# A change to a kernel

A Trainium2 kernel in raw Bass. Each change is traced through the code before it is run; then its result is given, and at the end why.

## The inputs

From the reference program:

~~~python
kernel_name = 'mk_decoder_preln_d1_seqx_r4_0ad0e3'
~~~

The reference program's inputs, by name, type and shape:

~~~text
x: float32 [8, 512, 256]
ctx_512: float32 [8, 512, 128]
L0_attn_W_qkv: float32 [768, 256]
L0_attn_b_qkv: float32 [768]
L0_attn_W_out: float32 [256, 256]
L0_attn_b_out: float32 [256]
L0_xattn_Wk: float32 [256, 256]
L0_xattn_bk: float32 [256]
L0_xattn_Wq: float32 [256, 256]
L0_xattn_bq: float32 [256]
L0_xattn_Wv: float32 [256, 256]
L0_xattn_bv: float32 [256]
L0_xattn_Wck: float32 [128, 256]
L0_xattn_bck: float32 [256]
L0_xattn_Wcq: float32 [256, 256]
L0_xattn_bcq: float32 [256]
L0_xattn_Wcv: float32 [128, 256]
L0_xattn_bcv: float32 [256]
L0_xattn_Wp: float32 [256, 256]
L0_xattn_bp: float32 [256]
L0_ffn_Wg: float32 [256, 16]
L0_ffn_w1: float32 [16, 256, 1024]
L0_ffn_w2: float32 [16, 1024, 256]
~~~

## The kernel

This version passes the check below. Parts that the changes do not touch are left out, as marked.

~~~python
from contextlib import ExitStack
import numpy as np
import concourse.bass as bass
from concourse import mybir
F32 = mybir.dt.float32
F16 = mybir.dt.float16
BF16 = mybir.dt.bfloat16
U32 = mybir.dt.uint32
ALU = mybir.AluOpType
ACT = mybir.ActivationFunctionType
AX_X = mybir.AxisListType.X
P = 128
NB, T, D, DC = 8, 512, 256, 128
H, HD = 16, 16
TT = T // P
FT = D // P
GH = 4
NG = H // GH
SLOTS = NG * TT * 2
S_UNITS = H * TT
LEAD = 12
E, CAP, F = 16, NB * T // 16, 1024
FF = F // P
STACK = 96
MROWS = STACK + 2
MSCALE = 1024.0
SM_SCALE = HD ** -0.5
P_RING = 4
# ... lines 29 to 36 stand in the diff
    def at(self, sem, k=0):
        return self.base[sem] + self.i * self.stride.get(sem, 0) + k if self.stride.get(sem, 0) \
            else self.base[sem] + k
    def batch(self, ahead=0):
        n = self.n + ahead
        if n < NB:
            return n + self.dn * self.i if self.dn else n
        b = (n - NB) // 2
        return b + (self.dn // 2) * self.i if self.dn else b
    def counts(self):
        c, run, prep, had = {}, self.kind is not None, self.nxt, self.prev is not None
# ... lines 48 to 58 left out
            c[s] = int(had)
        c["recip_stored"] = 16 * int(had)
# ... lines 61 to 79 stand in the diff
        c["zT_out"] = 2 * rt
        c["route_dve"] = ROUTE_STEPS * rt
        c["route_exp"] = c["onehot_out"] = c["index_out"] = rt
        c["scattered"] = 16 * TT * rt
# ... lines 84 to 131 stand in the diff
        cycle = {}
        for b in bodies:
# ... lines 134 to 152 left out
def need(eng, sem, value):
    if not isinstance(value, int) or value > 0:
        eng.wait_ge(sem, value)
def build(nc, a):
    blocks, total = plan()
    ctx = ExitStack()
    with ctx:
        def sb(name, shape, dt):
            return ctx.enter_context(nc.sbuf_tensor(name, shape, dt))
        def sem(name):
            return ctx.enter_context(nc.semaphore(name))
        parts_dram = nc.dram_tensor("parts_scratch", [2, 2, 2, D, T], F16).ap()
# ... lines 165 to 168 left out
        psK = ctx.enter_context(nc.psum_tensor("psK", [P, 2, 2, T], F32))
        psO = ctx.enter_context(nc.psum_tensor("psO", [P, T], F32))
        psM = ctx.enter_context(nc.psum_tensor("psM", [P, T], F32))
        X = sb("X", [P, NB, TT * D], F32)
        stack = sb("stack", [P, 2, 2, H * T], F16)
        probs = sb("probs", [P, P_RING, 2, T], F32)
        V = sb("V", [P, 2, TT, H * 2 * HD], F32)
        parts = sb("parts", [P, 2, FT, 2, T], F16)
        xn = sb("xn", [P, TT, D], F32)
        xT = sb("xT", [P, FT, T], F32)
        U = sb("U", [P, 2, T], F32)
# ... lines 180 to 185 left out
        wx = sb("wx", [P, 4, FT, D], F32)
# ... lines 187 to 190 left out
        rope_cs = shared[:, 0:1024].rearrange("p (s t) -> p s t", s=2)
        rope_x = shared[:, 1024:2048].rearrange("p (s t) -> p s t", s=2)
        rope_c = shared[:, 2048:2560]
        rope_s = shared[:, 2560:3072]
        wqkv = shared[:, 3072:4608].rearrange("p (k n) -> p k n", k=FT)
        attn_b = shared[:, 0:1024].rearrange("p (f t) -> p f t", f=FT)
        ctx_sb = shared[:, 1024:1536].rearrange("p (t c) -> p t c", t=TT)
        ctxT = shared[:, 1536:2048]
        zT = shared[:, 2048:3072].rearrange("p (f t) -> p f t", f=FT)
# ... lines 200 to 209 stand in the diff
        ident_h = sb("ident_h", [P, P], F16)
        negmax = sb("negmax", [P, 2, S_UNITS // NG], F32)
# ... lines 212 to 236 left out
        x0_in, x_in, w_in, w1_in0, cst_in = (sem(n) for n in ("x0_in", "x_in", "w_in", "w1_in0", "cst_in"))
        zeroed, rows_zero, stack_set0, stack_set1, cst_set, v_ones, misc_set = (
# ... lines 239 to 251 left out
        def stack_of(parity, q_or_k):
            return stack[:, parity, q_or_k, :].rearrange("p (h t) -> p h t", h=H)
# ... lines 254 to 259 left out
        def _(sp):
# ... lines 261 to 265 left out
            for j, name in enumerate(("A_bq", "A_bk", "L0_xattn_bq", "L0_xattn_bk", "L0_xattn_bcq", "L0_xattn_bck")):
                src = a["L0_attn_b_qkv"][D * j:D * (j + 1)] if j < 2 else a[name]
                with nc.allow_non_contiguous_dma("a bias per feature, once"):
                    sp.dma_start(bias_qk[:, j, :], src.rearrange("(f p) -> p f", p=P)).then_inc(w1_in0, 16)
            for j, src in enumerate((a["L0_attn_b_qkv"][2 * D:3 * D], a["L0_xattn_bv"], a["L0_xattn_bcv"])):
                sp.dma_start(bias_v[:, j, :], src.rearrange("(o n) -> o n", o=1).to_broadcast([P, D])).then_inc(w1_in0, 16)
            for j, src in enumerate((a["L0_attn_b_out"], a["L0_xattn_bp"])):
                sp.dma_start(bias_o[:, j, :], src.rearrange("(o n) -> o n", o=1).to_broadcast([P, D])).then_inc(w1_in0, 16)
            for n in range(1, NB):
                sp.dma_start(X[:, n, :].rearrange("p (t d) -> p t d", t=TT),
                             a["x"][n].rearrange("(t p) d -> p t d", p=P)).then_inc(x_in, 16)
            sp.dma_start(wo1[:, :, :], a["W_out_T"].rearrange("(k p) n -> p k n", p=P)).then_inc(w_in, 16)
            for j, name in enumerate(("L0_xattn_Wq", "L0_xattn_Wk", "L0_xattn_Wv", "L0_xattn_Wcq")):
                sp.dma_start(wx[:, j, :, :], a[name].rearrange("(k p) n -> p k n", p=P)).then_inc(w_in, 16)
            sp.dma_start(wc[:, 0, :], a["L0_xattn_Wck"]).then_inc(w_in, 16)
            sp.dma_start(wc[:, 1, :], a["L0_xattn_Wcv"]).then_inc(w_in, 16)
            sp.dma_start(wp[:, :, :], a["L0_xattn_Wp"].rearrange("(k p) n -> p k n", p=P)).then_inc(w_in, 16)
            sp.dma_start(wg[:, :, :], a["L0_ffn_Wg"].rearrange("(k p) n -> p k n", p=P)).then_inc(w_in, 16)
            sp.wait_ge(zeroed, 1)
            for j in range(2):
                sp.dma_start(rows_dram.rearrange("(j p r) d -> j p (r d)", j=2, p=P)[j],
# ... lines 287 to 299 stand in the diff
                        prev = g == NG - 1 and b.prev and t == 1
                        if not (mine or prev):
                            continue
                        k = (1 if b.prev else 0) + g + 1 if mine else 1
                        sp.wait_ge(s["av_out"], b.at("av_out", k))
                        if mine and g == 0:
                            need(sp, s["attn_out"], b.at("attn_out", int(b.prev is not None)))
                        for i in range(GH):
                            h = GH * g + i
                            sp.dma_start(packed[HD * (h % 8):HD * (h % 8 + 1), h // 8, :],
# ... lines 310 to 316 stand in the diff
                        for ft in range(FT):
# ... lines 318 to 338 stand in the diff
                            sp.dma_start(w2_sb[c], a["L0_ffn_w2"][c].rearrange("(k p) m -> p k m", p=P)).then_inc(w2_in[c], 16)
            sp.wait_ge(s["scattered"], total["scattered"])
# ... lines 341 to 362 left out
            for n in range(NB):
                sp.wait_ge(got_used, n * TT + TT)
                sp.dma_start(a["out"][n].rearrange("(t p) d -> p t d", p=P),
                             X[:, n, :].rearrange("p (t d) -> p t d", t=TT)).then_inc(out_stored, 16)
            sp.wait_ge(out_stored, 16 * NB)
        @block.tensor
        def _(pe):
            pe.wait_ge(cst_set, 7)
            pe.wait_ge(w1_in0, 16 * 13)
            for b in stretches(pe, blocks):
# ... lines 373 to 383 stand in the diff
                            pe.wait_ge(s["stack_in"], b.at("stack_in", 128))
                        need(pe, s["max_done"], b.at("max_done", k - 1))
                        n = (qt + 1) * P if kind == "B" else T
                        out = psS[:, u % 2, 0:n]
                        mm = nc.tensor.matmul(out, stack_of(par, 0)[0:STACK, h, qt * P:(qt + 1) * P],
                                              stack_of(par, 1)[0:STACK, h, 0:n], start=True, stop=kind != "B",
                                              skip_group_check=kind == "B")
                        if kind == "B":
# ... lines 392 to 397 stand in the diff
                            pe.wait_ge(s[f"negmax_in_{g % 2}"], b.at(f"negmax_in_{g % 2}", (0, 32, 32, 64)[g]))
                        need(pe, s["exp_done"], b.at("exp_done", t - 1))
                        q0 = q_from(b.kind, kt)
                        for i in range(2):
                            h = GH * g + 2 * hp + i
                            mm = nc.tensor.matmul(psK[:, t % 2, i, q0:T],
# ... lines 404 to 406 left out
                            if b.kind == "B":
                                mm = nc.tensor.matmul(psK[:, t % 2, i, q0:q0 + P], ident_bf, mask_k, start=False,
                                                      stop=True, skip_group_check=True)
                        mm.then_inc(s["scores_k"], 1)
                    if t % 2 and (b.kind if t > 1 else b.prev):
                        mine = t > 1
# ... lines 413 to 421 left out
                        for i in range(GH):
                            mm = nc.tensor.matmul(psO[32 * i:32 * i + 32, q0:T], v_of(par)[:, kt, GH * g + i, :],
# ... lines 424 to 429 stand in the diff
                        freed = b.freed(idx - 1)
# ... lines 431 to 437 stand in the diff
                        elif name == "ctxT":
                            pe.wait_ge(s["ctx_in"], b.at("ctx_in", 16))
                            for tt in range(TT):
                                mm = nc.tensor.transpose(psM[:, tt * P:(tt + 1) * P], ctx_sb[:, tt, :], ident)
# ... lines 442 to 463 stand in the diff
                                out = psM[:, i * D:(i + 1) * D]
                                if b.nxt == "C":
                                    mm = nc.tensor.matmul(out, ctxT[:, tt * P:(tt + 1) * P], wc[:, 1, :], start=True, stop=True)
                                    continue
                                for k in range(FT):
                                    w = wqkv[:, k, 2 * D:3 * D] if b.nxt == "A" else wx[:, 2, k, :]
                                    mm = nc.tensor.matmul(out, xT[:, k, tt * P:(tt + 1) * P], w, start=k == 0, stop=k == FT - 1)
                        elif name == "negmax":
# ... lines 472 to 474 left out
                            for qt in range(TT):
                                mm = nc.tensor.transpose(mrow_ps[0:2 * GH, qt * P:(qt + 1) * P],
                                                         mparts[:, qt, :, :].rearrange("p s h -> p (s h)"), ident_h[:, :])
                        elif name == "out":
# ... lines 479 to 482 left out
                            for i in range(2):
                                tt = 2 * j + i
                                for k in range(FT):
                                    mm = nc.tensor.matmul(psM[:, i * D:(i + 1) * D], attn[:, k, tt * P:(tt + 1) * P],
                                                          w[:, k, :], start=k == 0, stop=k == FT - 1)
                        elif name == "logits":
                            pe.wait_ge(s["zT_out"], b.at("zT_out", 2))
                            for tt in range(TT):
                                for k in range(FT):
                                    mm = nc.tensor.matmul(psM[:, tt * E:(tt + 1) * E], zT[:, k, tt * P:(tt + 1) * P],
# ... lines 493 to 551 left out
        def _(act):
            act.wait_ge(rows_zero, 32)
            act.wait_ge(w1_in0, 16 * 13)
            for b in stretches(act, blocks):
                np_ = 1 - b.parity
                jobs = b.jobs()
                for t in range(SLOTS):
                    if b.kind:
# ... lines 560 to 562 left out
                        if t >= 4:
                            need(act, s["av_done"], b.at("av_done", k))
                        elif b.prev:
# ... lines 566 to 571 stand in the diff
                            if name == "xT":
                                need(act, s["v_out"], b.at("v_out"))
                                nc.scalar.copy(xT[:, j, :], psM[:, :]).then_inc(s["xT_out"], 1)
                            elif name == "zT":
                                nc.scalar.copy(zT[:, j, :], psM[:, :]).then_inc(s["zT_out"], 1)
                            elif name == "ctxT":
# ... lines 578 to 585 stand in the diff
                                else:
                                    if j == 0:
                                        need(act, s["parts_stored"], b.at("parts_stored"))
                                    nc.scalar.activation(parts[:, qk, ft, 0, :], psM[:, :], ACT.Identity, bias=bias
                                                         ).then_inc(s["hi_out"], 1)
                            else:
# ... lines 592 to 594 left out
                                if b.kind:
                                    before = {1: (0, 0), 2: (1, 32), 3: (0, 32), 0: (1, 64)}[g]
                                    need(act, s[f"negmax_in_{before[0]}"], b.at(f"negmax_in_{before[0]}", before[1]))
                                nc.scalar.copy(mrows[:, :], psM[0:2 * GH, 0:T // 2].bitcast(F16)
                                               ).then_inc(s["negmax_rows"], 1)
                                act.wait_ge(s["negmax_rows"], b.at("negmax_rows", k))
                                par = b.parity if j else np_
# ... lines 602 to 608 stand in the diff
                            nc.scalar.copy(parts[:, j % 2, j // 2, 0, :], rope_s).then_inc(s["hi_out"], 1)
                        if name == "logits" and slot == t:
                            act.wait_ge(s["route_dve"], b.at("route_dve", 2))
                            nc.scalar.activation(rt[:, 1, :], rt[:, 0, :], ACT.Exp).then_inc(s["route_exp"], 1)
            def out_rows(e, c):
                act.wait_ge(rowsT_done, e + 1)
                need(act, hid_done, e * 4 - 4)
                nc.scalar.copy(rowsT[c].rearrange("p m s -> p (m s)"), psR[c]).then_inc(rowsT_out, 1)
            def out_y(e, c, stored):
                act.wait_ge(y_done, e + 1)
                need(act, eo_stored[c], stored)
                nc.scalar.copy(eo_sb[c].rearrange("p s m -> p (s m)"), psY[c]).then_inc(y_out, 1)
# ... lines 621 to 634 left out
        def _(dve):
            nc.vector.memset(probs[:, :, :, :], 0.0).then_inc(zeroed, 1)
            nc.vector.memset(minus_half[:, :], -0.5).then_inc(misc_set, 1)
            nc.vector.memset(filled[:, :], 0.0).then_inc(misc_set, 1)
# ... lines 639 to 645 stand in the diff
                             ).then_inc(cst_set, 1)
            dve.wait_ge(cst_set, 7)
            nc.vector.memset(stack[64:96, 0, :, :], 0.0).then_inc(stack_set0, 1)
# ... lines 649 to 657 stand in the diff
                    nc.vector.tensor_tensor(lnt[:, 0, :], mean_e, mean_o, ALU.add)
                    nc.vector.tensor_tensor(lnt[:, 1, :], mean_e, mean_o, ALU.subtract)
                    nc.vector.tensor_tensor(lnt[:, 2, :], ss_e, ss_o, ALU.add).then_inc(s["ln_step"], 1)
                    dve.wait_ge(s["ln_step"], b.at("ln_step", 3 * k - 2))
                    nc.vector.tensor_tensor(lnt[:, 3, :], lnt[:, 1, :], lnt[:, 1, :], ALU.mult).then_inc(s["ln_step"], 1)
                    nc.vector.tensor_scalar(lnt[:, 5, :], lnt[:, 0, :], 0.5, None, ALU.mult)
                    dve.wait_ge(s["ln_step"], b.at("ln_step", 3 * k - 1))
                    nc.vector.scalar_tensor_tensor(out=lnt[:, 4, :], in0=lnt[:, 3, :], scalar=D / 4.0, in1=lnt[:, 2, :],
                                                   op0=ALU.mult, op1=ALU.add).then_inc(s["ln_step"], 1)
# ... lines 667 to 687 stand in the diff
                        kind = has_s(b, later)
                        if not kind:
# ... lines 690 to 697 left out
                    if (b.kind and t in (4, 12, 20)) or (b.nxt and t == 28):
                        g = (t // 8 + 1) % NG
                        k = t // 8 + 1 if b.kind else 1
                        done = 2 * (t - 4) + 8 if b.kind else 16
                        view = negmax[:, g % 2, :].rearrange("p (h q) -> p q h", h=GH)
                        dve.wait_ge(s["max_done"], b.at("max_done", done))
                        need(dve, s["negmax_rows"], b.at("negmax_rows", k - 1))
                        nc.vector.tensor_scalar(mparts[:, :, 0, :], view, 1.0 / MSCALE, None, ALU.mult
                                                ).then_inc(s["negmax_hi"], 1)
                        dve.wait_ge(s["negmax_hi"], b.at("negmax_hi", k))
# ... lines 708 to 758 stand in the diff
                                tt = 2 * j + i
# ... lines 760 to 764 left out
                        elif name == "out":
                            dve.wait_ge(s["jobs_done"], done)
# ... lines 767 to 774 stand in the diff
                            dve.wait_ge(s["route_dve"], b.at("route_dve", k))
                        def wide(j):
                            return rt[:, j, :].rearrange("p (t e) -> p t e", e=E)
                        def over(j):
# ... lines 779 to 790 stand in the diff
                            chain(nc.vector.tensor_tensor(wide(2), wide(1), over(2), ALU.mult), 5)
                            chain(nc.vector.tensor_reduce(rs[:, 3, :], wide(2), AX_X, ALU.max), 6)
                            chain(nc.vector.tensor_tensor(wide(3), wide(2), over(3), ALU.is_ge), 7)
                            chain(nc.vector.scalar_tensor_tensor(out=rt[:, 4, :], in0=rt[:, 3, :], scalar=-1000.0,
                                                                 in1=expert_no, op0=ALU.mult, op1=ALU.add), 8)
# ... lines 796 to 802 stand in the diff
                            chain(nc.vector.tensor_tensor(filled[:, :], psM[:, TT * E:(TT + 1) * E], filled[:, :], ALU.add), 12)
                            chain(nc.vector.tensor_tensor(wide(1), wide(0), wide(5), ALU.mult), 13)
# ... lines 805 to 829 left out
            for n in range(NB):
                dve.wait_ge(got_in[n % P_RING], 16 * TT * (n // P_RING + 1))
                for tt in range(TT):
                    xs = X[:, n, tt * D:(tt + 1) * D]
# ... lines 834 to 837 left out
        def _(pool):
            pool.wait_ge(misc_set, 2)
            pool.wait_ge(w1_in0, 16 * 13)
            def rstd_of(b, k):
                need(pool, s["ln_var"], b.at("ln_var", k))
# ... lines 843 to 858 stand in the diff
                        pool.wait_ge(s["packed_1"], b.at("packed_1", 128))
                        if b.prev == "C":
# ... lines 861 to 865 left out
                        else:
                            dst = attn[:, :, :] if b.prev == "A" else attn_b
# ... lines 868 to 884 stand in the diff
                        pool.wait_ge(s["index_out"], b.at("index_out", 1))
                        for tt in range(TT):
# ... lines 887 to 890 left out
            for c in range(2):
                pool.wait_ge(eo_stored[c], 16 * (E // 2))
            for n in range(NB):
                if n >= P_RING:
                    pool.wait_ge(got_used, TT * (n - P_RING + 1))
                for tt in range(TT):
                    nc.gpsimd.indirect_dma_start(
                        out=got[:, n % P_RING, tt * D:(tt + 1) * D], out_offset=None, in_=expert_dram[:, :],
                        in_offset=bass.IndirectOffsetOnAxis(ap=gather_from[:, n, tt:tt + 1], axis=0)
                    ).then_inc(got_in[n % P_RING], 16)
# ... lines 901 to 919 stand in the diff
    import concourse.bacc as _bacc
# ... lines 921 to 923 left out
    consts, rope = _constants()
# ... lines 925 to 940 left out
~~~

## The check

Each version is built for the chip and then run in the instruction-level simulator with its race detector on. The run must end, and the outputs must be finite and agree with the reference within bounds. A version can fail by a data race, a semaphore race, a deadlock, NaN or inf, wrong values, a read of memory that it has not written, or a refusal by the build. The simulator fills memory that was never written with NaN and refuses most reads of bytes that still belong to an earlier tile.

## Change 1, to the kernel above

~~~diff
--- before.py
+++ after.py
@@ -29,8 +29,9 @@
 NEG = -1e30
 LN_EPS = 1e-5
 class Body:
-    def __init__(self, kind, prev, nxt, parity, n, dn=0, route=False):
-        self.kind, self.prev, self.nxt, self.parity, self.route = kind, prev, nxt, parity, route
+    def __init__(self, kind, prev, nxt, nx2, n, dn=0, route=False):
+        self.kind, self.prev, self.nxt, self.nx2, self.route = kind, prev, nxt, nx2, route
+        self.parity = n % 2
         self.fin = prev if prev in ("A", "C") else None
         self.n, self.dn = n, dn
         self.base, self.stride, self.i = {}, {}, 0
@@ -61,19 +62,20 @@
         c["recip_in"] = 16 * FT * int(had)
         c["attn_mul"] = int(self.prev == "C")
         c["jobs_done"] = len(self.jobs())
-        ln = int(prep in ("A", "B"))
+        ln = int(self.nx2 in ("A", "B"))
         rt = int(self.route)
         c["bn_done"] = c["ln_var"] = c["ln_rstd"] = c["ln_out"] = ln + rt
         c["ln_step"] = 3 * (ln + rt)
         c["x_bias"] = ln
         c["xT_out"] = 2 * ln
-        c["ctx_in"] = 16 * int(prep == "C")
-        c["ctxT_out"] = int(prep == "C")
-        rope = 4 * int(prep == "A")
+        c["ctx_in"] = 16 * int(self.nx2 == "C")
+        c["ctxT_out"] = int(self.nx2 == "C")
+        rope = 4 * int(self.nx2 == "A")
         for s in ("rope_in", "rope_cos", "rope_sin", "rope_out"):
             c[s] = rope
-        c["hi_out"] = c["lo_out"] = 4 if prep else 0
-        c["parts_stored"] = 64 if prep else 0
+        c["swap_in"] = 32 * rope
+        c["hi_out"] = c["lo_out"] = 4 if self.nx2 else 0
+        c["parts_stored"] = 64 if self.nx2 else 0
         c["stack_in"] = 128 if prep else 0
         c["v_out"] = 4 if prep else 0
         c["x_out"] = 2 if self.fin else 0
@@ -84,48 +86,46 @@
         return c
     def jobs(self):
         out = []
-        if self.nxt == "A":
-            out += [(2, "xT", 0), (3, "xT", 1), (4, "proj", 0), (5, "proj", 1), (6, "rope", 0), (7, "rope", 1),
-                    (8, "proj", 2), (9, "proj", 3), (10, "rope", 2), (11, "rope", 3), (14, "v", 0), (15, "v", 1)]
-        if self.nxt == "B":
-            out += [(2, "xT", 0), (3, "xT", 1)]
-        if self.nxt == "C":
-            out += [(2, "ctxT", 0)]
-        if self.nxt in ("B", "C"):
-            out += [(4, "proj", 0), (5, "proj", 1), (6, "proj", 2), (7, "proj", 3), (9, "v", 0), (10, "v", 1)]
+        if self.nxt:
+            out += [(2, "v", 0), (4, "v", 1), (29, "negmax", 0)]
         if self.kind:
             out += [(5, "negmax", 1), (13, "negmax", 2), (21, "negmax", 3)]
-        if self.nxt:
-            out += [(29, "negmax", 0)]
+        if self.nx2 in ("A", "B"):
+            out += [(7, "xT", 0), (9, "xT", 1), (11, "proj", 0), (14, "proj", 1), (17, "proj", 2), (20, "proj", 3)]
+        if self.nx2 == "C":
+            out += [(7, "ctxT", 0), (9, "proj", 0), (11, "proj", 1), (14, "proj", 2), (17, "proj", 3)]
         if self.fin:
-            out += [(16, "out", 0), (17, "out", 1)]
+            out += [(23, "out", 0), (25, "out", 1)]
         if self.route:
-            out += [(22, "zT", 0), (23, "zT", 1), (24, "logits", 0), (27, "count", 0)]
+            out += [(19, "zT", 0), (20, "zT", 1), (22, "logits", 0), (25, "count", 0)]
         return sorted(out, key=lambda j: j[0])
     def freed(self, idx):
         if idx < 0:
-            return ("negmax_rows" if self.nxt or self.kind else "route_dve"), 0
+            return ("rope_in" if self.n < 0 else "negmax_rows" if self.kind else "route_dve"), 0
         _, name, j = self.jobs()[idx]
         if name == "proj":
-            return ("rope_in" if self.nxt == "A" else "lo_out"), j + 1
+            return ("rope_in" if self.nx2 == "A" else "lo_out"), j + 1
         if name == "negmax":
             return "negmax_rows", (j if j else 4) if self.kind else 1
         return {"xT": ("xT_out", j + 1), "ctxT": ("ctxT_out", 1), "zT": ("zT_out", j + 1), "v": ("v_out", 2 * j + 2),
-                "rope": ("rope_sin", j + 1), "out": ("x_out", j + 1), "logits": ("route_dve", 2),
+                "out": ("x_out", j + 1), "logits": ("route_dve", 2),
                 "count": ("route_dve", 12)}[name]
 ROUTE_STEPS = 20
 def plan():
     blocks = [
-        (1, [Body(None, None, "A", 1, -1)]),
-        (1, [Body("A", None, "A", 0, 0)]),
-        (3, [Body("A", "A", "A", 1, 1, 2), Body("A", "A", "A", 0, 2, 2)]),
-        (1, [Body("A", "A", "B", 1, 7)]),
-        (1, [Body("B", "A", "C", 0, 8)]),
-        (1, [Body("C", "B", "B", 1, 9)]),
-        (6, [Body("B", "C", "C", 0, 10, 2), Body("C", "B", "B", 1, 11, 2, route=True)]),
-        (1, [Body("B", "C", "C", 0, 22)]),
-        (1, [Body("C", "B", None, 1, 23, route=True)]),
-        (1, [Body(None, "C", None, 0, 24, route=True)]),
+        (1, [Body(None, None, None, "A", -2)]),
+        (1, [Body(None, None, "A", "A", -1)]),
+        (1, [Body("A", None, "A", "A", 0)]),
+        (2, [Body("A", "A", "A", "A", 1, 2), Body("A", "A", "A", "A", 2, 2)]),
+        (1, [Body("A", "A", "A", "A", 5)]),
+        (1, [Body("A", "A", "A", "B", 6)]),
+        (1, [Body("A", "A", "B", "C", 7)]),
+        (1, [Body("B", "A", "C", "B", 8)]),
+        (1, [Body("C", "B", "B", "C", 9)]),
+        (6, [Body("B", "C", "C", "B", 10, 2), Body("C", "B", "B", "C", 11, 2, route=True)]),
+        (1, [Body("B", "C", "C", None, 22)]),
+        (1, [Body("C", "B", None, None, 23, route=True)]),
+        (1, [Body(None, "C", None, None, 24, route=True)]),
     ]
     total = {}
     for times, bodies in blocks:
@@ -200,10 +200,9 @@
         bias_v = sb("bias_v", [P, 3, D], F32)
         bias_o = sb("bias_o", [P, 2, D], F32)
         bias_qk = sb("bias_qk", [P, 6, FT], F32)
-        consts = sb("consts", [P, 5 * P + TT * E], F32)
+        consts = sb("consts", [P, 4 * P + TT * E], F32)
         ident = consts[:, 0:P]
-        rot = consts[:, P:2 * P]
-        expert_no = consts[:, 5 * P:5 * P + TT * E]
+        expert_no = consts[:, 4 * P:4 * P + TT * E]
         halves = sb("halves", [P, 4, P], BF16)
         ident_bf, mask_q, mask_k, tri = (halves[:, j, :] for j in range(4))
         ones_bf = sb("ones_bf", [P, P], BF16)
@@ -287,13 +286,13 @@
                              probs[:, :, :, :].rearrange("p r h t -> p (r h t)")).then_inc(rows_zero, 16)
             for b in stretches(sp, blocks):
                 np_ = 1 - b.parity
-                last = {}
+                jobs = b.jobs()
                 for t in range(SLOTS):
-                    if t == 0 and b.nxt == "C":
+                    if t == 0 and b.nx2 == "C":
                         need(sp, s["ctxT_out"], b.at("ctxT_out"))
-                        if b.n == 8:
+                        if b.n == 7:
                             sp.wait_ge(s["lo_out"], b.at("lo_out"))
-                        sp.dma_start(ctx_sb, a["ctx"][bass.ds(b.batch(1), 1)].rearrange("o (t p) c -> p (o t) c", p=P)
+                        sp.dma_start(ctx_sb, a["ctx"][bass.ds(b.batch(2), 1)].rearrange("o (t p) c -> p (o t) c", p=P)
                                      ).then_inc(s["ctx_in"], 16)
                     for g in range(NG):
                         mine = g < NG - 1 and b.kind and t == 8 * g + 9
@@ -310,7 +309,7 @@
                                          U[32 * i:32 * i + HD, g % 2, :]).then_inc(s[f"packed_{g % 2}"], 16)
                             sp.dma_start(sums[8 * h:8 * h + 8, :],
                                          U[32 * i + HD:32 * i + HD + 1, g % 2, :]).then_inc(s[f"packed_{g % 2}"], 16)
-                    if t == 3 and b.prev:
+                    if t == 4 and b.prev:
                         sp.wait_ge(s["recip_done"], b.at("recip_done", 1))
                         sp.dma_start(recip_dram.rearrange("h (c t) -> (h c) t", c=8), recip[:, :]).then_inc(s["recip_stored"], 16)
                         sp.wait_ge(s["recip_stored"], b.at("recip_stored", 16))
@@ -318,21 +317,26 @@
                             sp.dma_start(recipB[:, ft, :],
                                          recip_dram.rearrange("(f h o) t -> f h o t", f=FT, o=1)[ft].to_broadcast([8, HD, T])
                                          ).then_inc(s["recip_in"], 16)
-                    if b.nxt:
-                        for j, at in enumerate((9, 10, 13, 14) if b.nxt == "A" else (4, 5, 6, 7)):
-                            if t == at:
-                                ft, qk = j // 2, j % 2
-                                sp.wait_ge(s["lo_out"], b.at("lo_out", j + 1))
-                                sp.dma_start(parts_dram[np_, qk, :, ft * P:(ft + 1) * P, :].rearrange("s p t -> p s t"),
-                                             parts[:, qk, ft, :, :]).then_inc(s["parts_stored"], 16)
-                        if t == (14 if b.nxt == "A" else 8):
-                            sp.wait_ge((stack_set0, stack_set1)[np_], 2)
-                            need(sp, s["parts_stored"], b.at("parts_stored", 64))
-                            for qk, slots in ((0, (0, 0, 1, 1)), (1, (0, 1, 0, 1))):
-                                for j, part in enumerate(slots):
-                                    sp.dma_start(stack_of(np_, qk)[HD * j:HD * (j + 1), :, :],
-                                                 parts_dram[np_, qk, part].rearrange("(h d) t -> d h t", d=HD)
-                                                 ).then_inc(s["stack_in"], 16)
+                    if b.nxt and t == 2:
+                        sp.wait_ge((stack_set0, stack_set1)[np_], 2)
+                        sp.wait_ge(s["parts_stored"], b.at("parts_stored"))
+                        for qk, slots in ((0, (0, 0, 1, 1)), (1, (0, 1, 0, 1))):
+                            for j, part in enumerate(slots):
+                                sp.dma_start(stack_of(np_, qk)[HD * j:HD * (j + 1), :, :],
+                                             parts_dram[np_, qk, part].rearrange("(h d) t -> d h t", d=HD)
+                                             ).then_inc(s["stack_in"], 16)
+                    for slot, name, j in jobs:
+                        if name != "proj":
+                            continue
+                        ft, qk = j // 2, j % 2
+                        if b.nx2 == "A" and t == slot:
+                            sp.wait_ge(s["rope_in"], b.at("rope_in", j + 1))
+                            for o in range(2):
+                                sp.dma_start(rope_s[o::2, :], rope_x[1 - o::2, j % 2, :]).then_inc(s["swap_in"], 16)
+                        if t == slot + (3 if b.nx2 == "A" else 1):
+                            sp.wait_ge(s["lo_out"], b.at("lo_out", j + 1))
+                            sp.dma_start(parts_dram[b.parity, qk, :, ft * P:(ft + 1) * P, :].rearrange("s p t -> p s t"),
+                                         parts[:, qk, ft, :, :]).then_inc(s["parts_stored"], 16)
                     if b.n == 23 and t == 16:
                         for c in range(2):
                             sp.dma_start(w1_sb[c], a["L0_ffn_w1"][c].rearrange("(k p) f -> p k f", p=P)).then_inc(w1_in[c], 16)
@@ -373,11 +377,11 @@
                 np_ = 1 - b.parity
                 jobs = b.jobs()
                 for t in range(SLOTS):
-                    for j in range(2):
+                    def maxima(j):
                         later, u, k = s_unit(b, t, j)
                         kind = has_s(b, later)
                         if not kind:
-                            continue
+                            return
                         par = np_ if later else b.parity
                         h, qt = u // TT, u % TT
                         if later and u == 0:
@@ -392,6 +396,7 @@
                             mm = nc.tensor.matmul(psS[:, u % 2, n - P:n], ident_bf, mask_q, start=False, stop=True,
                                                   skip_group_check=True)
                         mm.then_inc(s["scores_q"], 1)
+                    maxima(0)
                     if b.kind:
                         g, kt, hp = t // 8, t % 8 // 2, t % 2
                         if t % 8 == 0:
@@ -424,6 +429,7 @@
                                                   probs[:, (unit + i // 2) % P_RING, i % 2, q0:T],
                                                   start=kt == 0, stop=kt == TT - 1, skip_group_check=True)
                         mm.then_inc(s["av_done"], 1)
+                    maxima(1)
                     for idx, (slot, name, j) in enumerate(jobs):
                         if slot != t:
                             continue
@@ -431,7 +437,7 @@
                         need(pe, s[freed[0]], b.at(*freed))
                         if name == "xT" or name == "zT":
                             route = name == "zT"
-                            ln_no = int(b.nxt in ("A", "B")) + 1 if route else 1
+                            ln_no = int(b.nx2 in ("A", "B")) + 1 if route else 1
                             pe.wait_ge(s["ln_out"], b.at("ln_out", ln_no))
                             for tt in range(TT):
                                 mm = nc.tensor.transpose(psM[:, tt * P:(tt + 1) * P], xn[:, tt, j * P:(j + 1) * P], ident)
@@ -442,22 +448,20 @@
                         elif name == "proj":
                             ft, qk = j // 2, j % 2
                             if j == 0:
-                                pe.wait_ge(w_in, 16 * 9) if b.nxt != "A" else None
-                                if b.nxt != "C":
+                                if b.nx2 != "A":
+                                    pe.wait_ge(w_in, 16 * 9)
+                                if b.nx2 != "C":
                                     pe.wait_ge(s["xT_out"], b.at("xT_out", 2))
-                            if b.nxt == "C" and qk == 1:
+                            if b.nx2 == "C" and qk == 1:
                                 pe.wait_ge(s["ctxT_out"], b.at("ctxT_out", 1))
                                 mm = nc.tensor.matmul(psM[:, :], wc[:, 0, ft * P:(ft + 1) * P], ctxT, start=True, stop=True)
                             else:
                                 for k in range(FT):
-                                    if b.nxt == "A":
+                                    if b.nx2 == "A":
                                         w = wqkv[:, k, qk * D + ft * P:qk * D + (ft + 1) * P]
                                     else:
-                                        w = wx[:, 3 if b.nxt == "C" else qk, k, ft * P:(ft + 1) * P]
+                                        w = wx[:, 3 if b.nx2 == "C" else qk, k, ft * P:(ft + 1) * P]
                                     mm = nc.tensor.matmul(psM[:, :], w, xT[:, k, :], start=k == 0, stop=k == FT - 1)
-                        elif name == "rope":
-                            pe.wait_ge(s["rope_in"], b.at("rope_in", j + 1))
-                            mm = nc.tensor.matmul(psM[:, :], rot, rope_x[:, j % 2, :], start=True, stop=True)
                         elif name == "v":
                             for i in range(2):
                                 tt = 2 * j + i
@@ -566,6 +570,20 @@
                             need(act, s["av_done"], b.at("av_done", t // 2))
                         nc.scalar.activation(probs[:, t % P_RING, :, q0:T], psK[:, t % 2, :, q0:T], ACT.Exp,
                                              scale=SM_SCALE).then_inc(s["exp_done"], 1)
+                    for g in range(NG):
+                        mine = g < NG - 1 and b.kind and t == 8 * g + 9
+                        prev = g == NG - 1 and b.prev and t == 1
+                        if mine or prev:
+                            k = int(b.prev is not None) + 4 * (g + 1) if mine else 1
+                            act.wait_ge(s["av_done"], b.at("av_done", k))
+                            if prev:
+                                used = b.at("packed_1")
+                            elif g % 2:
+                                used = b.at("packed_1", 128 if b.prev else 0)
+                            else:
+                                used = b.at("packed_0", 64 * g)
+                            need(act, s[f"packed_{g % 2}"], used)
+                            nc.scalar.copy(U[:, g % 2, :], psO[:, :]).then_inc(s["av_out"], 1)
                     for idx, (slot, name, j) in enumerate(jobs):
                         if slot == t and name in ("xT", "zT", "ctxT", "proj", "negmax"):
                             act.wait_ge(s["jobs_done"], b.at("jobs_done", idx + 1))
@@ -578,8 +596,8 @@
                                 nc.scalar.copy(ctxT, psM[:, :]).then_inc(s["ctxT_out"], 1)
                             elif name == "proj":
                                 ft, qk = j // 2, j % 2
-                                bias = bias_qk[:, 2 * "ABC".index(b.nxt) + qk, ft:ft + 1]
-                                if b.nxt == "A":
+                                bias = bias_qk[:, 2 * "ABC".index(b.nx2) + qk, ft:ft + 1]
+                                if b.nx2 == "A":
                                     need(act, s["rope_out"], b.at("rope_out", j - 1))
                                     nc.scalar.activation(rope_x[:, j % 2, :], psM[:, :], ACT.Identity, bias=bias
                                                          ).then_inc(s["rope_in"], 1)
@@ -602,7 +620,7 @@
                                 for part in range(2):
                                     act.dma_start(stack_of(par, 0)[STACK + part:STACK + part + 1, GH * g:GH * (g + 1), :],
                                                   mrows[GH * part:GH * (part + 1), :]).then_inc(s[f"negmax_in_{g % 2}"], 16)
-                        if name == "rope" and slot == t - 1:
+                        if name == "proj" and b.nx2 == "A" and t == slot + 2:
                             act.wait_ge(s["rope_out"], b.at("rope_out", j + 1))
                             if j == 0:
                                 need(act, s["parts_stored"], b.at("parts_stored"))
@@ -639,7 +657,7 @@
             dve.wait_ge(cst_in, 16)
             nc.vector.tensor_copy(ident_bf, ident).then_inc(cst_set, 1)
             nc.vector.tensor_copy(ident_h[:, :], ident).then_inc(cst_set, 1)
-            for j, dst in ((2, mask_q), (3, mask_k), (4, tri)):
+            for j, dst in ((1, mask_q), (2, mask_k), (3, tri)):
                 nc.vector.tensor_copy(dst, consts[:, j * P:(j + 1) * P]).then_inc(cst_set, 1)
             nc.vector.memset(ones_bf[:, :], 1.0).then_inc(cst_set, 1)
             nc.vector.memset(V[:, :, :, :].rearrange("p a k (h c) -> p (a k) h c", h=H)[:, :, :, HD:2 * HD], 1.0
@@ -649,9 +667,10 @@
             nc.vector.memset(stack[96:98, 0, 1, :], MSCALE).then_inc(stack_set0, 1)
             dve.wait_ge(w1_in0, 16 * 13)
             def layernorm(b, batch, t, first, k):
-                if t == first:
-                    for tt in range(TT):
+                if t in (first, first + 1):
+                    for tt in range(2 * (t - first), 2 * (t - first) + 2):
                         o = nc.vector.bn_stats(stats[:, tt, :], X[:, bass.ds(batch, 1), tt * D:(tt + 1) * D].rearrange("p o d -> p (o d)"))
+                if t == first + 1:
                     o.then_inc(s["bn_done"], 1)
                     need(dve, s["bn_done"], b.at("bn_done", k))
                     mean_e, ss_e, mean_o, ss_o = (stats[:, :, c] for c in (1, 2, 4, 5))
@@ -667,21 +686,23 @@
                     dve.wait_ge(s["ln_step"], b.at("ln_step", 3 * k))
                     nc.vector.tensor_scalar(lnt[:, 6, :], lnt[:, 4, :], 1.0 / D, LN_EPS, ALU.mult, ALU.add
                                             ).then_inc(s["ln_var"], 1)
-                if t == first + 1:
+                if t in (first + 2, first + 3):
                     dve.wait_ge(s["ln_rstd"], b.at("ln_rstd", k))
                     need(dve, s["scattered"], b.at("scattered"))
-                    for tt in range(TT):
+                    need(dve, s["xT_out"], b.at("xT_out", 2 * (k - 1)))
+                    for tt in range(2 * (t - first) - 4, 2 * (t - first) - 2):
                         o = nc.vector.tensor_scalar(xn[:, tt, :], X[:, bass.ds(batch, 1), tt * D:(tt + 1) * D].rearrange("p o d -> p (o d)"),
                                                     lnt[:, 5, tt:tt + 1], rstd[:, tt:tt + 1], ALU.subtract, ALU.mult)
+                if t == first + 3:
                     o.then_inc(s["ln_out"], 1)
             for b in stretches(dve, blocks):
                 np_ = 1 - b.parity
                 jobs = b.jobs()
-                ln = int(b.nxt in ("A", "B"))
+                ln = int(b.nx2 in ("A", "B"))
                 for t in range(SLOTS):
-                    if b.nxt == "B" and t == 0:
+                    if b.nx2 == "B" and t == 3:
                         need(dve, s["x_out"], b.at("x_out"))
-                    if b.route and t == 20:
+                    if b.route and t == 12:
                         need(dve, s["x_out"], b.at("x_out", 2 if b.fin else 0))
                     for j in range(2):
                         later, u, k = s_unit(b, t, j)
@@ -708,51 +729,29 @@
                         nc.vector.scalar_tensor_tensor(out=mparts[:, :, 1, :], in0=view, scalar=1.0 / MSCALE,
                                                        in1=mparts[:, :, 0, :], op0=ALU.mult, op1=ALU.subtract
                                                        ).then_inc(s["negmax_split"], 1)
-                    for g in range(NG):
-                        mine = g < NG - 1 and b.kind and t == 8 * g + 9
-                        prev = g == NG - 1 and b.prev and t == 1
-                        if mine or prev:
-                            k = int(b.prev is not None) + 4 * (g + 1) if mine else 1
-                            dve.wait_ge(s["av_done"], b.at("av_done", k))
-                            if prev:
-                                used = b.at("packed_1")
-                            elif g % 2:
-                                used = b.at("packed_1", 128 if b.prev else 0)
-                            else:
-                                used = b.at("packed_0", 64 * g)
-                            need(dve, s[f"packed_{g % 2}"], used)
-                            nc.vector.tensor_copy(U[:, g % 2, :], psO[:, :]).then_inc(s["av_out"], 1)
-                    if t == 3 and b.prev:
+                    if t == 4 and b.prev:
                         dve.wait_ge(s["packed_0"], b.at("packed_0"))
                         dve.wait_ge(s["packed_1"], b.at("packed_1", 128))
                         need(dve, s["recip_stored"], b.at("recip_stored"))
                         nc.vector.reciprocal(recip[:, :], sums[:, :]).then_inc(s["recip_done"], 1)
-                    if ln and t in (0, 1):
-                        if b.nxt == "A" and t == 0:
-                            dve.wait_ge(*((x0_in, 16) if b.n < 0 else (x_in, 16 * (NB - 1))))
-                        layernorm(b, b.batch(1), t, 0, 1)
-                    if b.n == -1 and t == 2:
+                    if ln and t in range(3, 7):
+                        if b.nx2 == "A" and t == 3:
+                            dve.wait_ge(*((x0_in, 16) if b.n == -2 else (x_in, 16 * (NB - 1))))
+                        layernorm(b, b.batch(2), t, 3, 1)
+                    if b.n == -2 and t == 7:
                         nc.vector.memset(stack[64:96, 1, :, :], 0.0).then_inc(stack_set1, 1)
                         nc.vector.memset(stack[96:98, 1, 1, :], MSCALE).then_inc(stack_set1, 1)
                     for idx, (slot, name, j) in enumerate(jobs):
                         if slot != t:
                             continue
                         done = b.at("jobs_done", idx + 1)
-                        if name == "proj" and b.nxt != "A":
+                        if name == "proj" and b.nx2 != "A":
                             ft, qk = j // 2, j % 2
                             dve.wait_ge(s["hi_out"], b.at("hi_out", j + 1))
                             nc.vector.scalar_tensor_tensor(
                                 out=parts[:, qk, ft, 1, :], in0=psM[:, :],
-                                scalar=bias_qk[:, 2 * "ABC".index(b.nxt) + qk, ft:ft + 1], in1=parts[:, qk, ft, 0, :],
+                                scalar=bias_qk[:, 2 * "ABC".index(b.nx2) + qk, ft:ft + 1], in1=parts[:, qk, ft, 0, :],
                                 op0=ALU.add, op1=ALU.subtract).then_inc(s["lo_out"], 1)
-                        elif name == "rope":
-                            dve.wait_ge(s["jobs_done"], done)
-                            need(dve, s["lo_out"], b.at("lo_out", j))
-                            nc.vector.tensor_tensor(rope_s, psM[:, :], rope_cs[:, 1, :], ALU.mult
-                                                    ).then_inc(s["rope_sin"], 1)
-                            dve.wait_ge(s["rope_sin"], b.at("rope_sin", j + 1))
-                            dve.wait_ge(s["rope_cos"], b.at("rope_cos", j + 1))
-                            nc.vector.tensor_tensor(rope_s, rope_s, rope_c, ALU.add).then_inc(s["rope_out"], 1)
                         elif name == "v":
                             dve.wait_ge(s["jobs_done"], done)
                             for i in range(2):
@@ -767,8 +766,12 @@
                             need(dve, s["x_bias"], b.at("x_bias", 0))
                             xs = X[:, bass.ds(b.batch(-1), 1), 2 * j * D:2 * (j + 1) * D].rearrange("p o d -> p (o d)")
                             nc.vector.tensor_tensor(xs, psM[:, :], xs, ALU.add).then_inc(s["x_out"], 1)
+                    for slot, name, j in jobs:
+                        if name == "proj" and b.nx2 == "A" and t == slot + 2:
+                            dve.wait_ge(s["rope_sin"], b.at("rope_sin", j + 1))
+                            nc.vector.tensor_tensor(rope_s, rope_s, rope_c, ALU.add).then_inc(s["rope_out"], 1)
                     if b.route:
-                        layernorm(b, b.batch(-1) if b.kind is None else b.batch(-2), t, 20, ln + 1)
+                        layernorm(b, b.batch(-1) if b.kind is None else b.batch(-2), t, 12, ln + 1)
                         step = [2 * 0]
                         def chain(ins, k):
                             ins.then_inc(s["route_dve"], 1)
@@ -779,12 +782,12 @@
                             return rs[:, j, :, None].to_broadcast([P, TT, E])
                         gb = b.batch(-1) if b.kind is None else b.batch(-2)
                         idx = [i for i, job in enumerate(jobs) if job[1] == "logits"][0]
-                        if t == 24:
+                        if t == 22:
                             dve.wait_ge(s["jobs_done"], b.at("jobs_done", idx + 1))
                             logits = psM[:, 0:TT * E].rearrange("p (t e) -> p t e", e=E)
                             chain(nc.vector.tensor_reduce(rs[:, 0, :], logits, AX_X, ALU.max), 1)
                             chain(nc.vector.tensor_tensor(wide(0), logits, over(0), ALU.subtract), 2)
-                        if t == 25:
+                        if t == 23:
                             dve.wait_ge(s["route_exp"], b.at("route_exp", 1))
                             chain(nc.vector.tensor_reduce(rs[:, 1, :], wide(1), AX_X, ALU.add), 3)
                             chain(nc.vector.reciprocal(rs[:, 2, :], rs[:, 1, :]), 4)
@@ -796,7 +799,7 @@
                             chain(nc.vector.tensor_reduce(rs[:, 4, :], wide(4), AX_X, ALU.min), 9)
                             chain(nc.vector.tensor_tensor(wide(5), wide(4), over(4), ALU.is_equal), 10)
                             nc.vector.tensor_copy(onehot[:, :], rt[:, 5, :]).then_inc(s["onehot_out"], 1)
-                        if t == 27:
+                        if t == 25:
                             dve.wait_ge(s["jobs_done"], b.at("jobs_done", idx + 2))
                             before = psM[:, 0:TT * E].rearrange("p (t e) -> p t e", e=E)
                             chain(nc.vector.tensor_tensor(wide(0), before, filled[:, None, :].to_broadcast([P, TT, E]), ALU.add), 11)
@@ -843,16 +846,16 @@
                 nc.gpsimd.tensor_tensor(rstd[:, :], lnt[:, 6, :], minus_half[:, :], ALU.pow).then_inc(s["ln_rstd"], 1)
             for b in stretches(pool, blocks):
                 jobs = b.jobs()
-                ln = int(b.nxt in ("A", "B"))
+                ln = int(b.nx2 in ("A", "B"))
                 for t in range(SLOTS):
-                    if ln and t == 0:
+                    if ln and t == 4:
                         rstd_of(b, 1)
-                    if ln and t == 3:
+                    if ln and t == 7:
                         need(pool, s["ln_out"], b.at("ln_out", 1))
-                        xs = X[:, bass.ds(b.batch(1), 1), :].rearrange("p o (t d) -> p (o t) d", t=TT)
-                        bo = bias_o[:, 0 if b.nxt == "A" else 1, None, :].to_broadcast([P, TT, D])
+                        xs = X[:, bass.ds(b.batch(2), 1), :].rearrange("p o (t d) -> p (o t) d", t=TT)
+                        bo = bias_o[:, 0 if b.nx2 == "A" else 1, None, :].to_broadcast([P, TT, D])
                         nc.gpsimd.tensor_tensor(xs, xs, bo, ALU.add).then_inc(s["x_bias"], 1)
-                    if t == 4 and b.prev:
+                    if t == 5 and b.prev:
                         pool.wait_ge(s["recip_in"], b.at("recip_in", 16 * FT))
                         need(pool, s["x_out"], b.at("x_out"))
                         pool.wait_ge(s["packed_0"], b.at("packed_0"))
@@ -868,17 +871,21 @@
                             nc.gpsimd.tensor_tensor(dst, packed[:, :, :], recipB[:, :, :], ALU.mult
                                                     ).then_inc(s["attn_out"], 1)
                     for slot, name, j in jobs:
-                        if name == "rope":
-                            if slot == t + 1:
+                        if name == "proj" and b.nx2 == "A":
+                            if t == slot + 1:
                                 pool.wait_ge(s["rope_in"], b.at("rope_in", j + 1))
                                 need(pool, s["rope_out"], b.at("rope_out", j))
                                 nc.gpsimd.tensor_tensor(rope_c, rope_x[:, j % 2, :], rope_cs[:, 0, :], ALU.mult
                                                         ).then_inc(s["rope_cos"], 1)
-                            if slot == t:
+                                pool.wait_ge(s["rope_cos"], b.at("rope_cos", j + 1))
+                                pool.wait_ge(s["swap_in"], b.at("swap_in", 32 * (j + 1)))
+                                nc.gpsimd.tensor_tensor(rope_s, rope_s, rope_cs[:, 1, :], ALU.mult
+                                                        ).then_inc(s["rope_sin"], 1)
+                            if t == slot + 2:
                                 pool.wait_ge(s["hi_out"], b.at("hi_out", j + 1))
                                 nc.gpsimd.tensor_tensor(parts[:, j % 2, j // 2, 1, :], rope_s, parts[:, j % 2, j // 2, 0, :],
                                                         ALU.subtract).then_inc(s["lo_out"], 1)
-                    if b.route and t == 20:
+                    if b.route and t == 13:
                         rstd_of(b, ln + 1)
                     if b.route and t == 28:
                         pool.wait_ge(rows_zero, 32)
@@ -901,19 +908,16 @@
 def _constants():
     i = np.arange(P)
     ident = np.eye(P, dtype=np.float32)
-    rot = np.zeros((P, P), np.float32)
-    rot[i[1::2], i[0::2]] = -1.0
-    rot[i[0::2], i[1::2]] = 1.0
     mask_q = np.where(i[None, :] > i[:, None], np.float32(NEG), np.float32(0))
     mask_k = np.ascontiguousarray(mask_q.T)
     before = (i[:, None] < i[None, :]).astype(np.float32)
     number = np.tile(np.arange(E, dtype=np.float32), (P, TT))
-    consts = np.concatenate([ident, rot, mask_q, mask_k, before, number], axis=1)
+    consts = np.concatenate([ident, mask_q, mask_k, before, number], axis=1)
     half = HD // 2
     theta = (np.float32(1.0) / np.float32(10000.0) ** (np.arange(half, dtype=np.float32) / np.float32(half)))
     freqs = np.arange(T, dtype=np.float32)[:, None] * theta[None, :].astype(np.float32)
     col = (i % HD) // 2
-    rope = np.stack([np.cos(freqs)[:, col].T, np.sin(freqs)[:, col].T]).astype(np.float32)
+    rope = np.stack([np.cos(freqs)[:, col].T, np.sin(freqs)[:, col].T * np.where(i % 2, 1, -1)[:, None]]).astype(np.float32)
     return consts, np.ascontiguousarray(rope)
 def kernel(**inputs):
     import numpy as _np
~~~

### Trace

Step 1. Hunks in order.
- `Body` gains `nx2`; parity becomes `n % 2`.
- `counts`: LN, context, rope, hi/lo and parts counts follow `nx2`; `swap_in` is new.
- `jobs`: v moves to slots 2 and 4; xT, ctxT and proj follow `nx2`; out moves from 16, 17 to 23, 25; route jobs move to 19, 20, 22, 25; rope jobs go.
- `freed(-1)` and `plan()` change, with a new first body n=-2.
- `consts` loses `rot`.
- SP: context load two batches ahead, stack load at t=2, rope swap by two DMAs, recip at t=4.
- PE: one maxima unit moves after the AV matmuls; the rope matmul goes.
- ACT: takes over the `U` copy from psO.
- DVE: layernorm spread over four slots, starting at 3, or at 12 for routing; route wait moved from 20 to 12.
- Pool: rope multiply by sin; rstd and bias at new slots.
- Constants: sign folded into sin.

Step 2. Parity and batches. Body n prepares unit n+2, which has the parity of n, so `parts_dram[b.parity...]` is written. Body n+1 loads from its `np_`, the same parity. Body -2 gives batch 0, body 5 gives batch 7, and body 6 gives n+2=8, so batch (8-8)//2=0. Body 11 with `dn=2` gives (13-8)//2=2 plus i. These agree.

Step 3. Stack load at t=2: can it overwrite rows that PE still reads for body n-1? The wait on `parts_stored` alone leaves body n-1's last scores uncovered. SP, however, at t=1 with `b.prev` runs `sp.wait_ge(s["av_out"], b.at("av_out", k))` with k=1. That increment needs PE's AV at t=1 of body n, which PE issues after every score matmul of body n-1, and the Trainium skill's tensor engine page says matmuls complete in program order. Where `prev` is None, body n-1 had no `kind`. Covered.

Step 4. Reuse of `parts_dram[p]`: it is read by the stack DMA of body n-1 and written in body n from slot 10 on. The write waits for `lo_out`, which follows a proj on PE, and PE had waited `stack_in` 128 in body n-1. Ordered.

Step 5. Rope, first trip j=0, slot 11. ACT writes `rope_x[:,0]` and increments `rope_in`; SP waits for 1 and sends two DMAs, raising `swap_in` to 32. Pool at t=12 waits `rope_in` 1, writes `rope_c`, waits `rope_cos` and `swap_in` 32, and multiplies `rope_s`. DVE at 13 adds after `rope_sin`; ACT copies after `rope_out`; Pool subtracts after `hi_out`.

For j=1 at t=14, is `rope_s` free? SP visits j=0 first, with `t == slot + 3`, and waits `lo_out` 1 before the j=1 swap. For j=2, ACT waits `rope_out` base+1 before reusing `rope_x[:,0]`. For j=3, slot 20, the parts store is at 23 <= 31. The chain holds. Sign: even rows get x[odd] times -sin, as `rot[odd, even] = -1` gave. The swap DMA steps partitions in dim 0. Whether `swap_in` is created depends on the semaphore list, which is left out.

Step 6. v reads xT written in the previous body. PE waited `xT_out` 2, or `ctxT_out` 1, at that body's proj. The overwrite at slots 7 and 9 waits for this body's `jobs_done` for a later PE job, so v's reads are past. The context load at n=7: body 6 has `nx2` B, so the last rope work was in body 5, and `lo_out` base covers `rope_x`. Closed.

Step 7. `U` copy on ACT at t=9: it waits `av_done` 1+4=5. PE's AVs at t=1,3,5,7,9 make five, and their exps precede the copy in ACT's order. SP still waits `av_out`, and ACT waits the packed counts. No cycle shows here; PE's wait before the next psO write is in left-out lines.

Step 8. psM reuse by `freed(-1)`. Body -2 needs 0. Body -1 needs `rope_in` base, 4, the last proj read of body -2. A body with `kind` needs the preceding negmax at slot 29. Body 24 needs `route_dve` base, past count's 12 in body 23. All name the previous reader.

Step 9. Routing against out. Does every routing body have its `x_out` before t=12? Body 11 is `("C", "B", "B", "C")`: prev is B, so `fin` is None, and the wait is `b.at("x_out", 0)`, satisfied by body 10's out jobs. Body 23 also has prev B, so the same.

Body 24 is `Body(None, "C", None, None, 24, route=True)`. Here `fin` is "C", so `jobs()` yields zT 19, zT 20, logits 22, out 23, out 25, count 25. `c["x_out"]` is 2. DVE at t=12 executes `need(dve, s["x_out"], b.at("x_out", 2 if b.fin else 0))`, a wait for base+2.

Step 10. Who increments `x_out`? The printed increment is DVE's own `nc.vector.tensor_tensor(xs, psM[:, :], xs, ALU.add).then_inc(s["x_out"], 1)`, in the out job, which DVE reaches at t=23 and t=25 of the same body. The base counts all earlier bodies, so bodies 0 to 23 bring exactly base. Vector's queue is strict FIFO, so the wait at t=12 stands in front of the two instructions that would satisfy it. Formerly out at 16 and 17 came before the wait at 20; the new order reverses them for this body alone.

Step 11. Can another engine free it? PE at slot 19 waits `ln_out` for the routing layernorm, which DVE has not begun, so PE never issues out at 23 either. Even with that matmul, DVE could not reach its add. Pool at t=13 waits `ln_var`, and SP's final wait for `scattered` also stays unmet. The stop is independent of timing.

Step 12. Remaining: in route loop bodies `nx2` is C, so `ln` is 0 and `xn` has one user. zT overlays `rope_c` and `rope_s`, last used in body 5. `consts` slices 1, 2, 3 and offset 4P match the new concatenation.

Step 13. The traced memory accesses are ordered by waits. The one certain fault is in body 24: DVE waits at t=12 for two `x_out` increments that only it issues, at t=23 and t=25. The forecast is a hang near the end of attention, on every schedule.

Verdict before the run: it deadlocks (chance of passing: 3 in 100).

### Result

The version deadlocked.

~~~text
DeadlockException: Deadlock detected!
simulate(): machine quiescent with 30 timeline(s) still parked — deadlock:
  core 0 I-1012: parked on SemWait { wait: SyncWait { sync_type: semaphore, id: 144, ant_name: Some("scattered"), wait_mode: sem_ge_imm, wait_value: Some(512), wait_reg: None }, receive_overhead_ns: 0 }
  core 0 I-13268: parked on SemWait { wait: SyncWait { sync_type: semaphore, id: 138, ant_name: Some("x_out"), wait_mode: sem_ge_imm, wait_value: Some(32), wait_reg: None }, receive_overhead_ns: 7 }
  core 0 I-13903: parked on SemWait { wait: SyncWait { sync_type: semaphore, id: 120, ant_name: Some("ln_var"), wait_mode: sem_ge_imm, wait_value: Some(24), wait_reg: None }, receive_overhead_ns: 35 }
[cut]
~~~

## Trying a fix

Steps 9 to 11 found it: `x_out` 32 is body 24's base 30 plus 2; `ln_var` 24 and `scattered` 512 follow. Placing `out` at 7 and 9 there also mends `b.at("jobs_done", idx + 2)`, which counts `out` 0 instead of `count` when `out` follows `logits`.

~~~diff
--- before.py
+++ after.py
@@ -96,5 +96,6 @@
             out += [(7, "ctxT", 0), (9, "proj", 0), (11, "proj", 1), (14, "proj", 2), (17, "proj", 3)]
         if self.fin:
-            out += [(23, "out", 0), (25, "out", 1)]
+            slots = (7, 9) if self.route else (23, 25)
+            out += [(slots[0], "out", 0), (slots[1], "out", 1)]
         if self.route:
             out += [(19, "zT", 0), (20, "zT", 1), (22, "logits", 0), (25, "count", 0)]
~~~

In body 24 Pool issues the attention product at t=5, so PE can issue `out` at 7 and 9, and DVE reaches both additions before its wait at t=12. `logits` and `count` become neighbours again, so `idx + 2` and `freed` name the right jobs. Job totals stay equal, and no other body has both `fin` and `route`. The remaining risk is a fault in the routing tail or expert phase that the stop hid; it looks small. Chance of passing: 87 in 100.

The patched version passed the check.

The run confirms that the stop is gone with `out` at 7 and 9 in body 24; the patched version was not run on a chip. The patch cures the fault and gives up the later `out` slots in that body alone. PE's own waits in the `out` job are in left-out lines, so that it can issue at 7 and 9 rests on the run. The `idx + 2` slip stood behind the stop, so no run tested it alone. `freed` needed no mending: it takes the preceding entry of the same sorted list, so it named the right job in the unpatched order too. Delaying the routing wait instead would also have moved `zT`, `logits`, `count` and the scatter at t=28.

## Why change 1 failed

The rule is program order on one engine: a wait cannot be met by an increment that stands behind it in the same stream. It comes from the code, and the PSUM page of the Trainium skill calls VectorE's queue strict FIFO. The passing kernel was protected by having out at 16 and 17, before the wait at 20. A chip would therefore hang too; not run there.

The trace in hindsight. Steps 9 to 11 decided it, and they hold. Step 5 left the creation of `swap_in` to unseen lines, and step 7 left PE's psO wait there. The build and the pass of the patched version answer the first and show no fault at the second in the simulator. The trace listed the new job order of body 24 but did not follow it into `b.at("jobs_done", idx + 2)`, so step 13's count of one fault is short: without the stop, DVE at t=25 could have read `psM` for `count` before PE had written it. Step 1's "two batches ahead" should be two units: from unit 8 on, `batch` counts one batch for every two units.

To carry over. When a rescheduling moves a wait and its increments to different slots of one engine's stream, compare their order in every body kind, the epilogue that combines both roles included, and recheck indices that assume which jobs are neighbours.
